# Ordering of the output-weight loads, and the off-chip staging of R's diagonal blocks split off to ScalarE's DMA queue with its own semaphore

A Trainium2 kernel in raw Bass, reviewed for correctness before it was run.

## The reference

~~~python
import numpy as np
import jax
import jax.numpy as jnp
def _softmax(x, axis=-1):
    return jax.nn.softmax(x, axis=axis)
def _gelu(x):
    return jax.nn.gelu(x, approximate=True)
def _silu(x):
    return jax.nn.silu(x)
def _sigmoid(x):
    return jax.nn.sigmoid(x)
def _layernorm(x, axis=-1, eps=1e-05):
    m = jnp.mean(x, axis=axis, keepdims=True)
    v = jnp.var(x, axis=axis, keepdims=True)
    return (x - m) / jnp.sqrt(v + eps)
def _scatter_add(tgt, idx, src, axis=0):
    return tgt.at[idx].add(src)
def _segment_sum(src, seg, n):
    return jax.ops.segment_sum(src, seg, n)
kernel_name = 'mk_prb_d1_jaxref_r8_8d8976'
def setup_inputs(seed: int=0):
    np.random.seed(seed)
    _w = jnp.asarray
    def _L0_attn_setup():
        import jax, jax.numpy as jnp
        import numpy as np
        B, T, DM, H, DH = (4, 256, 128, 16, 64)
        DI = H * DH
        CLIP = 1.0
        LN_EPS = 1e-05
        key = jax.random.key(seed)
        ks = jax.random.split(key, 9)
        def xav(k, shape):
            lim = float(np.sqrt(6.0 / (shape[0] + shape[1])))
            return jax.random.uniform(k, shape, jnp.float32, -lim, lim)
        def kai(k, shape):
            lim = float(1.0 / np.sqrt(shape[1]))
            return jax.random.uniform(k, shape, jnp.float32, -lim, lim)
        return {'x': jax.random.normal(ks[0], (B, T, DM), jnp.float32), 'Wq': xav(ks[1], (DI, DM)), 'Wk': xav(ks[2], (DI, DM)), 'Wv': xav(ks[3], (DI, DM)), 'Wa': kai(ks[4], (DI, DM)), 'ba': jnp.full((DI,), 3.0, jnp.float32), 'Wb': kai(ks[5], (H, DM)), 'bb': jnp.zeros((H,), jnp.float32), 'Wg': kai(ks[6], (H, DM)), 'bg': jnp.zeros((H,), jnp.float32), 'WaR': kai(ks[7], (DI, DM)), 'baR': jnp.full((DI,), 3.0, jnp.float32), 'Wo': xav(ks[8], (DM, DI)), 'ln_w': jnp.ones((DM,), jnp.float32), 'ln_b': jnp.zeros((DM,), jnp.float32)}
    _L0_attn_in = _L0_attn_setup()
    def _L0_ffn_setup():
        import jax, jax.numpy as jnp
        import numpy as np
        D_IN, D_HID = (128, 512)
        def _ternary(key, shape):
            return jax.random.randint(key, shape, -1, 2).astype(jnp.float32)
        def _tlin(x, w, s):
            return jnp.einsum('bsi,oi->bso', x, w) * s
        key = jax.random.key(seed)
        ks = jax.random.split(key, 12)
        inv = lambda fan: 1.0 / np.sqrt(fan).astype(np.float32)
        return {'x': jax.random.normal(ks[0], (4, 256, D_IN), dtype=jnp.float32), 'w1_w': _ternary(ks[1], (D_HID, D_IN)), 'w1_s': jax.random.uniform(ks[2], (D_HID,), dtype=jnp.float32) * inv(D_IN), 'w2_w': _ternary(ks[3], (D_HID, D_IN)), 'w2_s': jax.random.uniform(ks[4], (D_HID,), dtype=jnp.float32) * inv(D_IN), 'h1_w': _ternary(ks[5], (D_HID, D_HID)), 'h1_s': jax.random.uniform(ks[6], (D_HID,), dtype=jnp.float32) * inv(D_HID), 'h2_w': _ternary(ks[7], (D_HID, D_HID)), 'h2_s': jax.random.uniform(ks[8], (D_HID,), dtype=jnp.float32) * inv(D_HID), 'w3_w': _ternary(ks[9], (D_IN, D_HID)), 'w3_s': jax.random.uniform(ks[10], (D_IN,), dtype=jnp.float32) * inv(D_HID)}
    _L0_ffn_in = _L0_ffn_setup()
    _d = {'L0_attn_x': _L0_attn_in['x'], 'L0_attn_Wq': _L0_attn_in['Wq'], 'L0_attn_Wk': _L0_attn_in['Wk'], 'L0_attn_Wv': _L0_attn_in['Wv'], 'L0_attn_Wa': _L0_attn_in['Wa'], 'L0_attn_ba': _L0_attn_in['ba'], 'L0_attn_Wb': _L0_attn_in['Wb'], 'L0_attn_bb': _L0_attn_in['bb'], 'L0_attn_Wg': _L0_attn_in['Wg'], 'L0_attn_bg': _L0_attn_in['bg'], 'L0_attn_WaR': _L0_attn_in['WaR'], 'L0_attn_baR': _L0_attn_in['baR'], 'L0_attn_Wo': _L0_attn_in['Wo'], 'L0_attn_ln_w': _L0_attn_in['ln_w'], 'L0_attn_ln_b': _L0_attn_in['ln_b'], 'L0_ffn_w1_w': _L0_ffn_in['w1_w'], 'L0_ffn_w1_s': _L0_ffn_in['w1_s'], 'L0_ffn_w2_w': _L0_ffn_in['w2_w'], 'L0_ffn_w2_s': _L0_ffn_in['w2_s'], 'L0_ffn_h1_w': _L0_ffn_in['h1_w'], 'L0_ffn_h1_s': _L0_ffn_in['h1_s'], 'L0_ffn_h2_w': _L0_ffn_in['h2_w'], 'L0_ffn_h2_s': _L0_ffn_in['h2_s'], 'L0_ffn_w3_w': _L0_ffn_in['w3_w'], 'L0_ffn_w3_s': _L0_ffn_in['w3_s']}
    _x0 = _d['L0_attn_x']
    _d['L0_attn_x'] = jax.random.normal(jax.random.fold_in(jax.random.key(seed), 1), (16, 256, 128), dtype=_x0.dtype)
    del _x0
    return _d
def reference(L0_attn_x, L0_attn_Wq, L0_attn_Wk, L0_attn_Wv, L0_attn_Wa, L0_attn_ba, L0_attn_Wb, L0_attn_bb, L0_attn_Wg, L0_attn_bg, L0_attn_WaR, L0_attn_baR, L0_attn_Wo, L0_attn_ln_w, L0_attn_ln_b, L0_ffn_w1_w, L0_ffn_w1_s, L0_ffn_w2_w, L0_ffn_w2_s, L0_ffn_h1_w, L0_ffn_h1_s, L0_ffn_h2_w, L0_ffn_h2_s, L0_ffn_w3_w, L0_ffn_w3_s):
    def _L0_attn_ref(x, Wq, Wk, Wv, Wa, ba, Wb, bb, Wg, bg, WaR, baR, Wo, ln_w, ln_b):
        import jax, jax.numpy as jnp
        import numpy as np
        B, T, DM, H, DH = (4, 256, 128, 16, 64)
        DI = H * DH
        CLIP = 1.0
        LN_EPS = 1e-05
        Bs, Ts, _ = x.shape
        residual = x
        mu = jnp.mean(x, -1, keepdims=True)
        var = jnp.mean((x - mu) ** 2, -1, keepdims=True)
        xn = (x - mu) / jnp.sqrt(var + LN_EPS) * ln_w + ln_b
        q = (xn @ Wq.T).reshape(Bs, Ts, H, DH)
        k = (xn @ Wk.T).reshape(Bs, Ts, H, DH)
        v = (xn @ Wv.T).reshape(Bs, Ts, H, DH)
        alpha = jax.nn.sigmoid(xn @ Wa.T + ba).reshape(Bs, Ts, H, DH)
        aR = jax.nn.sigmoid(xn @ WaR.T + baR).reshape(Bs, Ts, H, DH)
        beta = jax.nn.sigmoid(xn @ Wb.T + bb)
        gamma = jax.nn.sigmoid(xn @ Wg.T + bg)
        tm = lambda a: jnp.moveaxis(a, 1, 0)
        xs = (tm(q), tm(k), tm(v), tm(alpha), tm(aR), tm(beta), tm(gamma))
        S0 = jnp.zeros((Bs, H, DH, DH), x.dtype)
        def step(carry, inp):
            S, R = carry
            q_t, k_t, v_t, a_t, aR_t, b_t, g_t = inp
            kn = k_t / jnp.maximum(jnp.linalg.norm(k_t, axis=-1, keepdims=True), 1e-12)
            pred = jnp.einsum('bhji,bhj->bhi', S, kn)
            r = jnp.clip(v_t - pred, -CLIP, CLIP)
            S = a_t[..., None] * S
            kp = jnp.einsum('bhd,bhde->bhe', kn, S)
            S = S + b_t[..., None, None] * kn[..., None] * (v_t - kp)[..., None, :]
            o = jnp.einsum('bhji,bhj->bhi', S, q_t)
            R = aR_t[..., None] * R
            kpR = jnp.einsum('bhd,bhde->bhe', kn, R)
            R = R + g_t[..., None, None] * kn[..., None] * (r - kpR)[..., None, :]
            o = o + jnp.einsum('bhji,bhj->bhi', R, q_t)
            return ((S, R), o)
        _, os = jax.lax.scan(step, (S0, S0), xs)
        out = jnp.moveaxis(os, 0, 1).reshape(Bs, Ts, DI) @ Wo.T
        return out + residual
    def _L0_ffn_ref(x, w1_w, w1_s, w2_w, w2_s, h1_w, h1_s, h2_w, h2_s, w3_w, w3_s):
        import jax, jax.numpy as jnp
        import numpy as np
        D_IN, D_HID = (128, 512)
        def _ternary(key, shape):
            return jax.random.randint(key, shape, -1, 2).astype(jnp.float32)
        def _tlin(x, w, s):
            return jnp.einsum('bsi,oi->bso', x, w) * s
        h = jax.nn.silu(_tlin(x, w1_w, w1_s)) * _tlin(x, w2_w, w2_s)
        h = jax.nn.gelu(_tlin(h, h1_w, h1_s), approximate=False)
        h = jax.nn.gelu(_tlin(h, h2_w, h2_s), approximate=False)
        return _tlin(h, w3_w, w3_s)
    x = L0_attn_x
    xn = _layernorm(x, axis=-1)
    x = x + _L0_attn_ref(xn, L0_attn_Wq, L0_attn_Wk, L0_attn_Wv, L0_attn_Wa, L0_attn_ba, L0_attn_Wb, L0_attn_bb, L0_attn_Wg, L0_attn_bg, L0_attn_WaR, L0_attn_baR, L0_attn_Wo, L0_attn_ln_w, L0_attn_ln_b) + _L0_ffn_ref(xn, L0_ffn_w1_w, L0_ffn_w1_s, L0_ffn_w2_w, L0_ffn_w2_s, L0_ffn_h1_w, L0_ffn_h1_s, L0_ffn_h2_w, L0_ffn_h2_s, L0_ffn_w3_w, L0_ffn_w3_s)
    return x
_drawn_inputs = setup_inputs
def setup_inputs(seed=0):
    import zlib
    import numpy as np
    out = dict(_drawn_inputs(seed))
    spreads = {'L0_attn_ba': (3.0, 0.2),
     'L0_attn_bb': (0.0, 0.1),
     'L0_attn_bg': (0.0, 0.1),
     'L0_attn_baR': (3.0, 0.2),
     'L0_attn_ln_w': (1.0, 0.2),
     'L0_attn_ln_b': (0.0, 0.1)}
    factors = {}
    for name, (base, spread) in spreads.items():
        noise = np.random.default_rng([zlib.crc32(name.encode()), seed]).standard_normal(out[name].shape)
        drawn = base * np.exp(spread * noise) if base else spread * noise
        out[name] = jnp.asarray(drawn.astype(out[name].dtype))
    for name, factor in factors.items():
        out[name] = (out[name] * factor).astype(out[name].dtype)
    return out
~~~

## The kernel before

This version failed with a semaphore race:

~~~text
SemaphoreRace: PE (I-38449) waits for semaphore $133 wo_loaded >= 1008, which can be met by SP (I-2251) (incremented it to 1008) and also by SP (I-2253) (incremented it to 1024): on hardware the wait may pass after either.
~~~

Parts that the change does not touch are left out, as marked.

~~~python
import math
from contextlib import ExitStack
import numpy as np
import concourse.bass as bass
from concourse import mybir
F32 = mybir.dt.float32
I32 = mybir.dt.int32
ALU = mybir.AluOpType
ACT = mybir.ActivationFunctionType
AX = mybir.AxisListType
P = 128
B, T, DM = 16, 256, 128
H, DH = 16, 64
DI = H * DH
HID = 512
NBLK = B * T // P
QD = H // 4
NQ = B * QD
LAST = NQ - 1
C = 64
NCH = T // C
SUB = 32
MID = SUB // 2 - 1
BASE = 16
NM = 2 * NCH * 2
RING = 4
EPS = 1e-5
NORM_MIN2 = 1e-24
NORM_SHIFT = 20
EXP_MAX = 180.0
FFN_TOK = 512
GROUPS = B * T // FFN_TOK
LANE_STEPS = 2 * (BASE - 1) + 1
OPS = 6
WCOLS = 5 * 256
KF_S, QF_S, KP_S, KF_R, QF_R = range(5)
M_ID, M_BD, M_TRI, M_Z0, M_Z1 = 0, 128, 256, 448, 480
NCONST = 512
SEMAPHORES = {
    "ld_const": "constants loaded", "ld_x": "x loaded", "ld_ffn": "FFN weights and scales loaded",
    "ld_small": "norm's affine, beta's, gamma's and the decays' biases, beta's and gamma's weights loaded",
    "dve_link": "VectorE's last step of the norms", "x_ready": "centred rows", "xc_sq": "their squares",
    "stat_ready": "variances", "rstd_sq": "deviations", "xn_ready": "first norm", "norm_done": "second norm",
    "xnT_ps": "four norm tiles turned in PSUM", "xnT_sb": "they are in SBUF",
    "bg_ps": "512 tokens of beta's and gamma's products", "bg_ready": "beta and gamma of 512 tokens in SBUF",
    "bg_out": "their table in DRAM", "nba": "negated decay biases",
    "up_ps": "up and gate products of 128 hidden units", "silu_sb": "silu of the gate", "h1_sb": "hidden layer 1",
    "g1_ps": "products of layer 2", "g1_sb": "their gelu", "g2_ps": "products of layer 3", "g2_sb": "their gelu",
    "down_ps": "down products", "down_used": "they are scaled", "ffn_added": "acc holds them (one more than groups)",
    "acc_init": "acc starts as x + norm(x)", "acc_out": "acc in DRAM",
    "zeroed": "GpSimd's zeros", "ready": "buffers of attention hold their zeros (VectorE, GpSimd)",
    "x_zeroed": "x_dram holds zeros",
    "w_loaded": "projection weights", "wo_loaded": "rows of Wo", "beta_in": "beta and gamma of the quad on all partitions (2 DMAs)",
    "k_ps": "k in PSUM", "q_ps": "q in PSUM", "a_ps": "S's decay gate in PSUM", "n2_ps": "squared norms", "r_ps": "R's decay gate in PSUM",
    "v_ps": "v in PSUM, tokens on partitions", "k_sq": "squares of k", "q_sb": "q in SBUF", "ea_sb": "exp(-z) of S", "er_sb": "exp(-z) of R",
    "cl_s": "S's held in range", "cl_r": "R's held in range", "ls_sb": "log decays of S", "lr_sb": "log decays of R",
    "n2_cl": "squared norms held above the floor", "rn_ln": "their logarithms", "rn_sb": "one over the norms",
    "kn": "normed k", "cum": "running sums of log decays within a chunk (2)", "dm": "sums from the anchors",
    "dfar": "first halves' sums from the second anchor, and second anchor to chunk's end", "vt_sb": "v in SBUF",
    "e_rel": "decays from the anchor", "e_k": "decays to the anchor", "e_full": "decays from the chunk's begin, and of the chunk",
    "kb": "k times beta and gamma", "kdiag": "K^ of the own half", "kfar": "K^ of the first half for the second",
    "kk": "k's operands", "kq": "all operands of the products", "kf": "k against the state", "ea1": "one over S's gate", "kfull": "operands against the state",
    "kend": "k decayed to the chunk's end", "kT_ps": "turned in PSUM (2)", "kT_sb": "turned in SBUF (2)",
    "pr_ps": "products in PSUM (6 a quad)", "pr_sb": "masked in SBUF (6 a quad)",
    "n_out": "N's diagonal blocks in DRAM (8 DMAs a quad)", "n_in": "one block a lane (2 DMAs)",
    "lane_step": "GpSimd's steps of the substitution (LANE_STEPS a quad)",
    "x_out": "inverses of 16 in DRAM (2 DMAs)", "x_in": "on their blocks (4 DMAs)", "zt": "turned",
    "nx0": "N X in PSUM, level 0", "p0_sb": "negated in SBUF", "zd0": "times Z in PSUM", "z0": "Z's 32-blocks complete",
    "xc": "turned", "nx1": "N X in PSUM, level 1", "p1_sb": "negated in SBUF", "zd1": "times Z in PSUM", "z1": "Z complete",
    "sw_ps": "what S foretells (3)", "sw_sb": "right-hand side (3)", "sy_ps": "solved (4)", "sy_sb": "in SBUF (4)",
    "ss_ps": "S's update (3)", "ss_sb": "S after the chunk (3)", "sp_ps": "predictions (4)", "sr_sub": "v less prediction (4)", "r_sb": "clipped (4)",
    "rw_ps": "what R foretells (3)", "rw_sb": "right-hand side (3)", "ry_ps": "solved (4)", "ry_sb": "in SBUF (4)",
    "rs_ps": "R's update (3)", "rs_sb": "R after the chunk (3)", "o_ps": "outputs in PSUM", "o_sb": "in SBUF",
    "out_ps": "output projection in PSUM", "acc_in": "the batch's rows of acc in SBUF", "acc_add": "projection added", "stored": "output in DRAM",
}
def constant_tiles():
    r = np.arange(P)[:, None]
    c = np.arange(P)[None, :]
    out = np.zeros((P, NCONST), np.float32)
    out[:, M_ID:M_ID + P] = r == c
    out[:, M_BD:M_BD + P] = (r // DH) == (c // DH)
    s, t = r % C, np.arange(C)[None, :]
    for kind, strict in enumerate((1, 0, 1)):
        out[:, M_TRI + kind * C:M_TRI + (kind + 1) * C] = s + strict <= t
    for i in range(2):
        out[:, M_Z0 + i * BASE:M_Z0 + (i + 1) * BASE] = (r // SUB % 2 == i) & (r % SUB < BASE)
    out[:, M_Z1:M_Z1 + SUB] = r % C < SUB
    return out
def delta_rule_layer(nc, x, win, woT, wbg_in, bbg_in, nb_in, lnw, lnb,
                     w1T, w2T, h1T, h2T, w3T, s1, s2, sh1, sh2, s3, consts, out):
    ctx = ExitStack()
    with ctx:
        def sb(name, cols, dt=F32, rows=P):
            return ctx.enter_context(nc.sbuf_tensor(name, [rows, cols], dt))
        bank = [ctx.enter_context(nc.psum_tensor(f"bank{i}", [P, 512], F32)) for i in range(8)]
        s = {name: ctx.enter_context(nc.semaphore(name)) for name in SEMAPHORES}
        cst = sb("cst", NCONST)
        small = sb("small", 3)
        xhT = sb("xhT", B * T)
        nba = sb("nba", 4 * QD)
        lnp = sb("lnp", 2)
        bbg = sb("bbg", 1)
        wbg = sb("wbg", 2 * H)
        ident = cst[:, M_ID:M_ID + P]
        def v3(ap, a):
            return ap.rearrange("p (a c) -> p a c", a=a)
        def v4(ap, a, b):
            return ap.rearrange("p (a b c) -> p a b c", a=a, b=b)
        block = ctx.enter_context(nc.Block())
        with ExitStack() as pa:
            def sa(name, cols):
                return pa.enter_context(nc.sbuf_tensor(name, [P, cols], F32))
# ... lines 113 to 130 left out
        with ExitStack() as pb:
            def sbb(name, cols, rows=P):
                return pb.enter_context(nc.sbuf_tensor(name, [rows, cols], F32))
            def ring(name, n, cols):
                return [sbb(f"{name}{i}", cols) for i in range(n)]
            wt = sbb("wt", WCOLS)
            wo = ring("wo", 2, 2 * DM)
# ... lines 138 to 155 left out
            KQF = ring("KQF", RING, 5 * 2 * (T - C))
# ... lines 157 to 159 left out
            AS = ring("AS", 3, NCH * 2 * 3 * C)
            AR = ring("AR", 3, NCH * 2 * 2 * C)
# ... lines 162 to 165 left out
            XF = sbb("XF", NM * C)
# ... lines 167 to 179 left out
        n_dram = nc.dram_tensor("n_dram", (2, 4, NM, SUB, SUB), F32).ap()
        x_dram = nc.dram_tensor("x_dram", (2, 4, NM, SUB, SUB), F32).ap()
        beta_dram = nc.dram_tensor("beta_dram", (2 * H, B * T), F32).ap()
        acc_dram = nc.dram_tensor("acc_dram", (P, B * T), F32).ap()
        PA0, PA1, PR0, PR1, IV, SB, RB, OB = bank
        hd = [slice(h * DH, (h + 1) * DH) for h in range(2)]
        def kqf(n, kind, p, c):
            o = (kind * 2 + p) * (T - C) + (c - 1) * C
            return KQF[n % RING][:, o:o + C]
        def prod(n, y, c, p, kind):
            o = ((c * 2 + p) * (3 - y) + kind) * C
            return (AS, AR)[y][n % 3][:, o:o + C]
        def zf(n, y, c, p):
            m = y * 2 * NCH + c * 2 + p
            return Zf[n % 2][:, m * C:(m + 1) * C]
        def pc(t, p):
            return t[:, p * DH:(p + 1) * DH]
        def on(n):
            return 0 <= n <= LAST
        def need(eng, name, value):
            if value > 0:
                eng.wait_ge(s[name], value)
        @block.sync
        def _(sp):
            sp.dma_start(xa[:, :].rearrange("p (n m) -> p n m", n=NBLK), x.rearrange("(n p) m -> p n m", p=P)).then_inc(s["ld_x"], 16)
            sp.dma_start(cst[:, :], consts).then_inc(s["ld_const"], 16)
            sp.dma_start(lnp[:, 0:1], lnw).then_inc(s["ld_small"], 16)
            sp.dma_start(lnp[:, 1:2], lnb).then_inc(s["ld_small"], 16)
            sp.dma_start(wbg[:, :], wbg_in).then_inc(s["ld_small"], 16)
            sp.dma_start(bbg[0:2 * H, :], bbg_in).then_inc(s["ld_small"], 16)
            sp.dma_start(nba[:, :], nb_in).then_inc(s["ld_small"], 16)
            sp.dma_start(w1[:, :], w1T).then_inc(s["ld_ffn"], 16)
            sp.dma_start(w2[:, :], w2T).then_inc(s["ld_ffn"], 16)
            sp.dma_start(v3(hw1[:, :], 4), h1T.rearrange("(k p) n -> p k n", p=P)).then_inc(s["ld_ffn"], 16)
            sp.dma_start(v3(hw2[:, :], 4), h2T.rearrange("(k p) n -> p k n", p=P)).then_inc(s["ld_ffn"], 16)
            sp.dma_start(v3(w3[:, :], 4), w3T.rearrange("(k p) n -> p k n", p=P)).then_inc(s["ld_ffn"], 16)
            for i, w in enumerate((s1, s2, sh1, sh2)):
                sp.dma_start(sc[:, 4 * i:4 * i + 4], w).then_inc(s["ld_ffn"], 16)
            sp.dma_start(s3b[:, :], s3.partition_broadcast(P)).then_inc(s["ld_ffn"], 16)
            sp.wait_ge(s["bg_ready"], 8)
            sp.dma_start(beta_dram, btab[0:2 * H, :]).then_inc(s["bg_out"], 16)
            sp.wait_ge(s["ffn_added"], GROUPS + 1)
            sp.dma_start(acc_dram, acc[:, :]).then_inc(s["acc_out"], 16)
            sp.wait_ge(s["bg_out"], 16)
            sp.wait_ge(s["ready"], 2)
            sp.dma_start(x_dram.rearrange("r e m a b -> (r e m) (a b)"), XF[:, :]).then_inc(s["x_zeroed"], 16)
            def load_weights(n):
                need(sp, "v_ps", n)
                sp.dma_start(wt[:, :], win[(n % QD) * P:(n % QD + 1) * P, :]).then_inc(s["w_loaded"], 16)
            def load_beta(n):
                need(sp, "kb", n)
                for h in range(2):
                    src = beta_dram.rearrange("(g h r) t -> g h r t", g=QD, h=2)[n % QD, h][:, (n // QD) * T:(n // QD + 1) * T]
                    sp.dma_start(v3(beta[hd[h], :], 4), src.partition_broadcast(DH)).then_inc(s["beta_in"], 16)
            def load_wo(n):
                need(sp, "out_ps", n - 1)
                sp.dma_start(v3(wo[n % 2][:, :], 2), woT[(n % QD) * 2 * P:(n % QD + 1) * 2 * P, :].rearrange("(p r) m -> r p m", p=2)).then_inc(s["wo_loaded"], 16)
            def lanes_out(n):
                need(sp, "lane_step", (n + 1) * LANE_STEPS)
                need(sp, "x_in", (n - 1) * 4 * 16)
                if n == 0:
                    sp.wait_ge(s["x_zeroed"], 16)
                half_lanes = 4 * NM
                for j in range(2):
                    blk = slice(j * BASE, (j + 1) * BASE)
                    sp.dma_start(x_dram[n % 2].rearrange("e m a b -> (e m) a b")[:, blk, blk],
                                 v3(lane_x[j * half_lanes:(j + 1) * half_lanes, :], BASE)).then_inc(s["x_out"], 16)
                need(sp, "x_out", (n + 1) * 2 * 16)
                need(sp, "nx0", n)
                need(sp, "zt", n)
                for e in range(4):
                    i = e % 2
                    sp.dma_start(v3(XF[e * SUB:(e + 1) * SUB, :], NM)[:, :, i * SUB:(i + 1) * SUB],
                                 x_dram[n % 2, e].rearrange("m a b -> a m b")).then_inc(s["x_in"], 16)
            def blocks_out(n, y):
                need(sp, "pr_sb", OPS * n + (NCH, OPS)[y])
                if y == 0:
                    need(sp, "n_in", (n - 1) * 2 * 16)
                for e in range(4):
                    quad, cols = slice(e * SUB, (e + 1) * SUB), slice(e % 2 * SUB, (e % 2 + 1) * SUB)
                    src = (AS, AR)[y][n % 3][quad, :].rearrange("p (m k t) -> p m k t", m=2 * NCH, t=C)[:, :, 0, cols]
                    sp.dma_start(n_dram[n % 2, e, y * 2 * NCH:(y + 1) * 2 * NCH].rearrange("m s t -> s m t"), src).then_inc(s["n_out"], 16)
            def lanes_in(n):
                need(sp, "n_out", (n + 1) * 8 * 16)
                need(sp, "lane_step", n * LANE_STEPS)
                half_lanes = 4 * NM
                for j in range(2):
                    blk = slice(j * BASE, (j + 1) * BASE)
                    sp.dma_start(v3(lane_n[j * half_lanes:(j + 1) * half_lanes, :], BASE),
                                 n_dram[n % 2].rearrange("e m s t -> (e m) s t")[:, blk, blk]).then_inc(s["n_in"], 16)
            def load_acc(b):
                need(sp, "acc_out", 16)
                need(sp, "stored", (b - 1) * 16)
                sp.dma_start(rows[b % 2][:, :], acc_dram[:, b * T:(b + 1) * T]).then_inc(s["acc_in"], 16)
            def store_acc(b):
                need(sp, "acc_add", QD * (b + 1))
                sp.dma_start(out[b * T:(b + 1) * T, :].rearrange("(n p) m -> p n m", p=P), v3(rows[b % 2][:, :], 2)).then_inc(s["stored"], 16)
            def body(k):
                if on(k + 1):
                    lanes_out(k + 1)
                if on(k):
                    load_wo(k)
                    if k % QD == 0:
                        load_acc(k // QD)
                if on(k + 2):
                    blocks_out(k + 2, 0)
                    blocks_out(k + 2, 1)
                    lanes_in(k + 2)
                if on(k + 4):
                    load_weights(k + 4)
                    load_beta(k + 4)
                if on(k - 1) and (k - 1) % QD == QD - 1:
                    store_acc((k - 1) // QD)
            load_weights(0)
            load_beta(0)
            for k in range(-3, LAST + 2):
                body(k)
            sp.wait_ge(s["stored"], B * 16)
        @block.tensor
        def _(pe):
            pe.wait_ge(s["ld_const"], 16)
            for norm, (src, sem, val) in enumerate(((xc, s["xn_ready"], 1), (sq, s["norm_done"], 1))):
                pe.wait_ge(sem, val)
                for gr in range(8):
                    if norm:
                        pe.wait_ge(s["xnT_sb"], gr + 1)
                    for j in range(4):
                        n = 4 * gr + j
                        ins = pe.transpose(bank[gr][:, j * P:(j + 1) * P], src[:, n * P:(n + 1) * P], ident)
                    ins.then_inc(s["xnT_ps"], 1)
            pe.wait_ge(s["xnT_sb"], 16)
            pe.wait_ge(s["ld_small"], 16 * 5)
            for n in range(8):
                pe.matmul(bank[n][0:2 * H, :], wbg[:, :], xhT[:, n * 512:(n + 1) * 512], start=True, stop=True).then_inc(s["bg_ps"], 1)
            pe.wait_ge(s["ld_ffn"], 16 * 10)
            pe.wait_ge(s["bg_ready"], 8)
            with pe.Fori(0, GROUPS) as gi:
                for o in range(4):
                    if o >= 2:
                        pe.wait_ge(s["h1_sb"], gi * 4 + (o - 1))
                    pe.matmul(bank[2 * (o % 2)][:, :], w1[:, o * P:(o + 1) * P], xnT[:, bass.ds(gi * FFN_TOK, FFN_TOK)], start=True, stop=True)
                    pe.matmul(bank[2 * (o % 2) + 1][:, :], w2[:, o * P:(o + 1) * P], xnT[:, bass.ds(gi * FFN_TOK, FFN_TOK)], start=True, stop=True).then_inc(s["up_ps"], 1)
                for o in range(4):
                    if o == 0:
                        pe.wait_ge(s["ffn_added"], gi + 1)
                    if o >= 2:
                        pe.wait_ge(s["g1_sb"], gi * 4 + (o - 1))
                    for k in range(4):
                        if o == 0:
# ... lines 329 to 375 left out
            def project_v(n):
                need(pe, "n2_cl", n + 1)
                for c in range(NCH):
                    for h in range(2):
                        ins = pe.matmul(PA1[hd[h], c * P:(c + 1) * P], xh(n)[:, c * C:(c + 1) * C], wt[:, 4 * 256 + h * P:4 * 256 + (h + 1) * P],
# ... lines 381 to 392 left out
            def products(n, g):
                y, chunks = (0, (g,)) if g < NCH else (1, (2 * (g - NCH), 2 * (g - NCH) + 1))
                kinds, kq_first = (3, 0) if y == 0 else (2, 3)
                dst = (PR0, PR1)[g % 2]
                need(pe, "kq", n + 1)
                need(pe, "kdiag", n + 1)
                need(pe, "kfar", n + 1)
                need(pe, "pr_sb", OPS * n + g - 1)
                for ci, c in enumerate(chunks):
                    for p in range(2):
                        m = (y * 2 + p) * NCH + c
                        o = (ci * 2 + p) * kinds * C
                        for i in range(2):
# ... lines 406 to 410 left out
            def level0_nx(n):
                need(pe, "x_in", (n + 1) * 4 * 16)
                need(pe, "pr_sb", OPS * (n + 1))
                need(pe, "z1", n)
                need(pe, "acc_add", n - 1)
                for y in range(2):
                    for c in range(NCH):
                        for p in range(2):
                            m = y * 2 * NCH + c * 2 + p
                            for e in range(4):
                                r = slice(e * SUB, (e + 1) * SUB)
                                ins = pe.matmul(IV[r, m * BASE:(m + 1) * BASE], prod(n, y, c, p, 0)[r, e % 2 * SUB:(e % 2 + 1) * SUB],
                                                XF[r, m * C + e % 2 * SUB:m * C + e % 2 * SUB + BASE], start=True, stop=True)
                ins.then_inc(s["nx0"], 1)
            def level0_zd(n):
                need(pe, "p0_sb", n + 1)
                need(pe, "zt", n + 1)
                for m in range(NM):
                    for e in range(4):
                        r = slice(e * SUB, (e + 1) * SUB)
                        o = m * C + e % 2 * SUB + BASE
                        ins = pe.matmul(IV[e * SUB:e * SUB + BASE, 256 + m * BASE:256 + (m + 1) * BASE], P0[r, m * BASE:(m + 1) * BASE],
                                        Zf[n % 2][r, o:o + BASE], start=True, stop=True)
                ins.then_inc(s["zd0"], 1)
            def level1_nx(n):
                need(pe, "xc", n + 1)
                for y in range(2):
                    for c in range(NCH):
                        for p in range(2):
                            m = y * 2 * NCH + c * 2 + p
                            for h in range(2):
                                r, t = slice(h * C, h * C + SUB), slice(h * C + SUB, (h + 1) * C)
                                ins = pe.matmul(IV[t, m * SUB:(m + 1) * SUB], prod(n, y, c, p, 0)[r, SUB:C], Xc[r, m * SUB:(m + 1) * SUB],
                                                start=True, stop=True)
                ins.then_inc(s["nx1"], 1)
            def level1_zd(n):
                need(pe, "p1_sb", n + 1)
                for m in range(NM):
                    for h in range(2):
                        r, t = slice(h * C, h * C + SUB), slice(h * C + SUB, (h + 1) * C)
                        ins = pe.matmul(IV[r, m * SUB:(m + 1) * SUB], P1[t, m * SUB:(m + 1) * SUB], Zf[n % 2][t, m * C + SUB:(m + 1) * C],
                                        start=True, stop=True)
# ... lines 453 to 546 left out
            def project_out(n):
                need(pe, "o_sb", n + 1)
                need(pe, "wo_loaded", (n + 1) * 16)
                need(pe, "z1", min(n + 2, NQ))
                need(pe, "acc_add", n)
# ... lines 552 to 639 left out
            for k in range(-3, LAST + 2):
                body(k)
        @block.vector
        def _(dve):
            chain = [0]
# ... lines 645 to 656 left out
            mean, var, std, rstd = (st[:, i * NBLK:(i + 1) * NBLK] for i in range(4))
            for i, (src, cen, dst) in enumerate(((xa, xc, xc), (xc, sq, sq))):
                link(dve.tensor_reduce(mean, n3(src), axis=AX.X, op=ALU.add))
                link(dve.tensor_scalar(mean, mean, 1.0 / DM, None, ALU.mult))
                dve.tensor_tensor(n3(cen), n3(src), bc(mean), ALU.subtract).then_inc(s["x_ready"], 1)
                dve.wait_ge(s["x_ready"], i + 1)
                dve.wait_ge(s["xc_sq"], i + 1)
# ... lines 664 to 688 left out
            dve.memset(rst[:, :], 1.0)
            for t in AS + AR:
                dve.memset(t[:, :], 0.0)
            dve.drain().then_inc(s["zeroed"], 1)
# ... lines 693 to 711 left out
            def running_sums(n, y):
                need(dve, ("ls_sb", "lr_sb")[y], n + 1)
                if y == 0:
                    need(dve, "e_full", n)
                    need(dve, "dfar", n)
                o = slice(y * 2 * T, (y + 1) * 2 * T)
                dve.tensor_tensor_scan(cum[:, o], rst[:, :], dk[:, o], 0.0, ALU.mult, ALU.add).then_inc(s["cum"], 1)
            def from_anchors(n):
# ... lines 720 to 730 left out
            def own_half(n):
                need(dve, "e_k", n + 1)
                need(dve, "kb", n + 1)
                need(dve, "pr_ps", OPS * n)
                need(dve, "kend", n)
                dve.tensor_tensor(v4(Kt[:, :], NM, 3)[:, :, 0:3:2, :], v4(ek[:, 0:4 * T], NM, 2), v4(kb[:, :], NM, 2), ALU.mult).then_inc(s["kdiag"], 1)
            def operands_k(n):
                need(dve, "e_rel", n + 1)
                need(dve, "kn", n + 1)
                need(dve, "pr_ps", OPS * n)
                dve.tensor_tensor(v3(kq[:, :], 5)[:, 0:4:3, :], v3(erel[:, :], 2), both(kn), ALU.mult).then_inc(s["kk"], 1)
            def operands_q(n):
# ... lines 743 to 748 left out
            def mask_products(n, g):
                need(dve, "pr_ps", OPS * n + g + 1)
                src = (PR0, PR1)[g % 2]
                if g < NCH:
                    dst, kinds, reps = AS[n % 3][:, g * 6 * C:(g + 1) * 6 * C], 3, 2
                else:
                    dst, kinds, reps = AR[n % 3][:, (g - NCH) * 8 * C:(g - NCH + 1) * 8 * C], 2, 4
                mask = cst[:, M_TRI:M_TRI + kinds * C].bitcast(I32).unsqueeze(1).to_broadcast([P, reps, kinds * C])
                dve.copy_predicated(v3(dst, reps), mask, v3(src[:, 0:reps * kinds * C], reps)).then_inc(s["pr_sb"], 1)
            def turn_inverse(n):
                need(dve, "x_in", (n + 1) * 4 * 16)
                need(dve, "ry_ps", 4 * (n - 1))
                dve.transpose(Zf[n % 2][:, :], XF[:, :]).then_inc(s["zt"], 1)
            def level0(n):
                need(dve, "zd0", n + 1)
                need(dve, "zt", n + 1)
                mask = v3(cst[:, M_Z0:M_Z0 + SUB].bitcast(I32), 2).unsqueeze(1).to_broadcast([P, NM, 2, BASE])
                src = v3(IV[:, 256:512], NM).unsqueeze(2).to_broadcast([P, NM, 2, BASE])
                zv = Zf[n % 2][:, :].rearrange("p (m i e t) -> p m i e t", m=NM, i=2, e=2)[:, :, :, 1, :]
                dve.copy_predicated(zv, mask, src).then_inc(s["z0"], 1)
            def turn_level0(n):
                need(dve, "z0", n + 1)
# ... lines 771 to 779 left out
            def s_state(n, c):
# ... lines 781 to 783 left out
                else:
                    need(dve, "ss_sb", 3 * n + c)
                    need(dve, "e_full", n + 1)
                    for p in range(2):
                        ins = dve.scalar_tensor_tensor(out=pc(Sst[(c + 1) % 2], p), in0=pc(Sst[c % 2], p), scalar=dec[n % RING][:, p * NCH + c:p * NCH + c + 1],
                                                       in1=SB[:, 2 * P + p * DH:2 * P + (p + 1) * DH], op0=ALU.mult, op1=ALU.add)
                    ins.then_inc(s["ss_sb"], 1)
# ... lines 791 to 799 left out
            def r_state(n, c):
# ... lines 801 to 803 left out
                else:
                    need(dve, "rs_sb", 3 * n + c)
                    for p in range(2):
                        o = (2 + p) * NCH + c
                        ins = dve.scalar_tensor_tensor(out=pc(Rst[(c + 1) % 2], p), in0=pc(Rst[c % 2], p), scalar=dec[n % RING][:, o:o + 1],
                                                       in1=RB[:, 2 * P + p * DH:2 * P + (p + 1) * DH], op0=ALU.mult, op1=ALU.add)
# ... lines 810 to 891 left out
            for k in range(-3, LAST + 2):
                body(k)
        @block.gpsimd
        def _(pool):
            def far(n):
# ... lines 897 to 919 left out
            def far_half(n):
                need(pool, "e_k", n + 1)
                need(pool, "kb", n + 1)
                need(pool, "pr_ps", OPS * n)
                need(pool, "kend", n)
                pool.tensor_tensor(v3(Kt[:, :], NM)[:, :, SUB:2 * SUB], v3(ek[:, 4 * T:6 * T], NM), v3(kb[:, :], NM)[:, :, 0:SUB], ALU.mult).then_inc(s["kfar"], 1)
            def to_end(n):
                need(pool, "kdiag", n + 1)
                need(pool, "kfar", n + 1)
                need(pool, "kT_ps", 2 * n)
                pool.tensor_tensor(v4(kend[:, :], 4, 3), v4(Kt[:, :], 4, NCH)[:, :, 0:3, SUB:],
                                   v3(ek[:, 6 * T:], 4)[:, :, 0:3].unsqueeze(3).to_broadcast([P, 4, 3, C]), ALU.mult).then_inc(s["kend"], 1)
            def small_inverses(n):
                L = P
                done = n * LANE_STEPS
                need(pool, "x_out", n * 2 * 16)
                pool.tensor_copy(lane_x[:, :], lane_id[:, :]).then_inc(s["lane_step"], 1)
                need(pool, "n_in", (n + 1) * 2 * 16)
                xv = v3(lane_x[:, :], BASE)
                for m in range(BASE - 1):
# ... lines 940 to 963 left out
            for k in range(-3, LAST + 2):
                body(k)
        @block.scalar
        def _(act):
            def stats(i, src, dst):
                act.wait_ge(s["x_ready"], i + 1)
                act.activation(dst[:, :], src[:, :], ACT.Square).then_inc(s["xc_sq"], 1)
                act.wait_ge(s["stat_ready"], i + 1)
                act.activation(st[:, 2 * NBLK:3 * NBLK], st[:, NBLK:2 * NBLK], ACT.Sqrt, bias=small[:, 2:3]).then_inc(s["rstd_sq"], 1)
# ... lines 973 to 1012 left out
                    col = (n % QD) * 4 + y * 2 + p
                    ins = act.activation(ea[:, (y * 2 + p) * T:(y * 2 + p + 1) * T], PA1[:, p * T:(p + 1) * T], ACT.Exp, scale=-1.0, bias=nba[:, col:col + 1])
                ins.then_inc(s[("ea_sb", "er_sb")[y]], 1)
            def log_decay(n, y):
                need(act, ("cl_s", "cl_r")[y], n + 1)
                o = slice(y * 2 * T, (y + 1) * 2 * T)
                act.activation(dk[:, o], ea[:, o], ACT.Ln, bias=small[:, 0:1]).then_inc(s[("ls_sb", "lr_sb")[y]], 1)
            def norms(n):
                need(act, "n2_cl", n + 1)
                act.activation(n2[:, :], n2[:, :], ACT.Ln, scale=float(2 ** NORM_SHIFT)).then_inc(s["rn_ln"], 1)
                need(act, "rn_ln", n + 1)
                act.activation(n2[:, :], n2[:, :], ACT.Exp, scale=-0.5, bias=small[:, 1:2]).then_inc(s["rn_sb"], 1)
            def copy_v(n):
                need(act, "v_ps", n + 1)
                need(act, "sr_sub", 4 * (n - RING + 1))
                act.activation(vt[n % RING][:, :], PA1[:, :], ACT.Copy).then_inc(s["vt_sb"], 1)
            def from_begin(n):
                need(act, "cum", 2 * n + 2)
                need(act, "kfull", n)
                need(act, "rs_sb", 3 * (n - RING + 1))
                act.activation(dec[n % RING][:, :], v3(cum[:, :], NM)[:, :, C - 1], ACT.Exp, scale=-1.0)
                act.activation(v3(efull[:, :], 4), v3(cum[:, :], 4)[:, :, C:], ACT.Exp, scale=-1.0).then_inc(s["e_full"], 1)
            def from_anchor(n):
                need(act, "dm", n + 1)
                need(act, "kq", n)
                act.activation(erel[:, :], dk[:, 0:4 * T], ACT.Exp, scale=-1.0).then_inc(s["e_rel"], 1)
            def to_anchor(n):
                need(act, "dfar", n + 1)
                need(act, "kdiag", n)
                need(act, "kend", n)
                act.activation(ek[:, :], dk[:, :], ACT.Exp).then_inc(s["e_k"], 1)
            def copy_kend(n):
                need(act, "rs_ps", 3 * (n - RING + 1))
                for y in range(2):
                    need(act, "kT_ps", 2 * n + y + 1)
                    act.activation(kendT[n % RING][:, y * 2 * (T - C):(y + 1) * 2 * (T - C)], (PA0, PA1)[y][:, 0:2 * (T - C)], ACT.Copy).then_inc(s["kT_sb"], 1)
            def level0(n):
                need(act, "nx0", n + 1)
                act.activation(P0[:, :], IV[:, 0:NM * BASE], ACT.Copy, scale=-1.0).then_inc(s["p0_sb"], 1)
            def level1(n):
                need(act, "nx1", n + 1)
                act.activation(P1[:, :], IV[:, :], ACT.Copy, scale=-1.0).then_inc(s["p1_sb"], 1)
            def s_solved(n, c):
                need(act, "sy_ps", 4 * n + c + 1)
                act.activation(yS[c % 2][:, :], SB[:, P:2 * P], ACT.Copy).then_inc(s["sy_sb"], 1)
            def r_solved(n, c):
                need(act, "ry_ps", 4 * n + c + 1)
                act.activation(yR[c % 2][:, :], RB[:, P:2 * P], ACT.Copy).then_inc(s["ry_sb"], 1)
            def copy_out(n):
                need(act, "o_ps", n + 1)
                need(act, "out_ps", n)
                act.activation(oS[:, :].rearrange("p (r c t) -> p c r t", r=2, c=NCH), v4(OB[:, :], NCH, 2), ACT.Copy).then_inc(s["o_sb"], 1)
            def body(k):
                a, b, l, d, e = on(k + 3), on(k + 2), on(k + 1), on(k), on(k - 1)
                if a:
                    squares(k + 3)
                if e:
                    copy_out(k - 1)
                if a:
                    copy_q(k + 3)
                if d:
                    s_solved(k, 0)
                if a:
                    gate(k + 3, 0)
                    gate(k + 3, 1)
                if d:
                    r_solved(k, 0)
                if a:
                    log_decay(k + 3, 0)
                    log_decay(k + 3, 1)
                if d:
                    s_solved(k, 1)
                if a:
                    norms(k + 3)
                    from_begin(k + 3)
                if d:
                    r_solved(k, 1)
                if a:
                    from_anchor(k + 3)
                if d:
                    s_solved(k, 2)
                if a:
                    to_anchor(k + 3)
                    copy_v(k + 3)
                if l:
                    level0(k + 1)
                if d:
                    r_solved(k, 2)
                if b:
                    copy_kend(k + 2)
                if d:
                    s_solved(k, 3)
                if l:
                    level1(k + 1)
                if d:
                    r_solved(k, 3)
            for k in range(-3, LAST + 2):
                body(k)
def kernel(**inputs):
    import concourse.bacc as _bacc
    from concourse import mybir as _mybir
    from concourse.bass_utils import run_bass_kernel_spmd as _run
    a = {k.removeprefix("L0_"): np.asarray(w) for k, w in inputs.items()}
    arrays = {
        "x": a["attn_x"].reshape(B * T, DM),
        "win": np.concatenate(
            [a[f"attn_{w}"].reshape(QD, 4 * DH, DM).transpose(0, 2, 1) for w in ("Wq", "Wk", "Wa", "WaR")]
            + [a["attn_Wv"].reshape(QD, 2, 2, DH, DM).transpose(0, 4, 2, 1, 3).reshape(QD, DM, 4 * DH)], axis=2).reshape(QD * DM, WCOLS),
        "woT": a["attn_Wo"].T,
        "wbg": np.stack([a["attn_Wb"], a["attn_Wg"]]).reshape(2, QD, 2, 2, DM).transpose(4, 1, 3, 0, 2).reshape(DM, 2 * H),
        "bbg": np.stack([a["attn_bb"], a["attn_bg"]]).reshape(2, QD, 2, 2).transpose(1, 3, 0, 2).reshape(2 * H, 1),
        "nb": np.stack([a["attn_ba"].reshape(QD, 2, P), a["attn_baR"].reshape(QD, 2, P)], axis=1).transpose(3, 0, 1, 2).reshape(P, 4 * QD),
        "lnw": a["attn_ln_w"].reshape(DM, 1), "lnb": a["attn_ln_b"].reshape(DM, 1),
        "w1T": a["ffn_w1_w"].T, "w2T": a["ffn_w2_w"].T, "h1T": a["ffn_h1_w"].T, "h2T": a["ffn_h2_w"].T,
        "w3T": a["ffn_w3_w"].T,
        **{n: a[k].reshape(HID // P, P).T for n, k in (("s1", "ffn_w1_s"), ("s2", "ffn_w2_s"), ("sh1", "ffn_h1_s"), ("sh2", "ffn_h2_s"))},
        "s3": a["ffn_w3_s"],
        "consts": constant_tiles().reshape(P, NCONST),
    }
    nc = _bacc.Bacc("TRN2", target_bir_lowering=False, num_devices=1)
    feed, args = {}, []
    for name, w in arrays.items():
        w = np.ascontiguousarray(w)
        feed[f"in_{name}"] = w
        args.append(nc.dram_tensor(f"in_{name}", w.shape, _mybir.dt.from_np(w.dtype), kind="ExternalInput").ap())
    out = nc.dram_tensor("out_y", (B * T, DM), F32, kind="ExternalOutput").ap()
# ... lines 1139 to 1142 left out
~~~

## The change

The change makes each load of Wo wait for the previous one, so that two loads never count on `wo_loaded` at once. It also splits the export of N's 32x32 diagonal blocks. SP keeps S's four DMAs a quad, while ScalarE issues R's four on its own queue and counts them on a new semaphore, `n_out_r`. `lanes_in` waits for both counts before it reads the blocks' 16x16 diagonal blocks back one per lane, so the two halves leave in parallel.

~~~diff
--- before.py
+++ after.py
@@ -61,9 +61,9 @@
     "kb": "k times beta and gamma", "kdiag": "K^ of the own half", "kfar": "K^ of the first half for the second",
     "kk": "k's operands", "kq": "all operands of the products", "kf": "k against the state", "ea1": "one over S's gate", "kfull": "operands against the state",
     "kend": "k decayed to the chunk's end", "kT_ps": "turned in PSUM (2)", "kT_sb": "turned in SBUF (2)",
     "pr_ps": "products in PSUM (6 a quad)", "pr_sb": "masked in SBUF (6 a quad)",
-    "n_out": "N's diagonal blocks in DRAM (8 DMAs a quad)", "n_in": "one block a lane (2 DMAs)",
+    "n_out": "N's diagonal blocks of S in DRAM (4 DMAs a quad)", "n_out_r": "R's (4 DMAs)", "n_in": "one block a lane (2 DMAs)",
     "lane_step": "GpSimd's steps of the substitution (LANE_STEPS a quad)",
     "x_out": "inverses of 16 in DRAM (2 DMAs)", "x_in": "on their blocks (4 DMAs)", "zt": "turned",
     "nx0": "N X in PSUM, level 0", "p0_sb": "negated in SBUF", "zd0": "times Z in PSUM", "z0": "Z's 32-blocks complete",
     "xc": "turned", "nx1": "N X in PSUM, level 1", "p1_sb": "negated in SBUF", "zd1": "times Z in PSUM", "z1": "Z complete",
@@ -232,8 +232,9 @@
                     src = beta_dram.rearrange("(g h r) t -> g h r t", g=QD, h=2)[n % QD, h][:, (n // QD) * T:(n // QD + 1) * T]
                     sp.dma_start(v3(beta[hd[h], :], 4), src.partition_broadcast(DH)).then_inc(s["beta_in"], 16)
             def load_wo(n):
                 need(sp, "out_ps", n - 1)
+                need(sp, "wo_loaded", n * 16)
                 sp.dma_start(v3(wo[n % 2][:, :], 2), woT[(n % QD) * 2 * P:(n % QD + 1) * 2 * P, :].rearrange("(p r) m -> r p m", p=2)).then_inc(s["wo_loaded"], 16)
             def lanes_out(n):
                 need(sp, "lane_step", (n + 1) * LANE_STEPS)
                 need(sp, "x_in", (n - 1) * 4 * 16)
@@ -250,18 +251,18 @@
                 for e in range(4):
                     i = e % 2
                     sp.dma_start(v3(XF[e * SUB:(e + 1) * SUB, :], NM)[:, :, i * SUB:(i + 1) * SUB],
                                  x_dram[n % 2, e].rearrange("m a b -> a m b")).then_inc(s["x_in"], 16)
-            def blocks_out(n, y):
-                need(sp, "pr_sb", OPS * n + (NCH, OPS)[y])
-                if y == 0:
-                    need(sp, "n_in", (n - 1) * 2 * 16)
+            def blocks_out(n):
+                need(sp, "pr_sb", OPS * n + NCH)
+                need(sp, "n_in", (n - 1) * 2 * 16)
                 for e in range(4):
                     quad, cols = slice(e * SUB, (e + 1) * SUB), slice(e % 2 * SUB, (e % 2 + 1) * SUB)
-                    src = (AS, AR)[y][n % 3][quad, :].rearrange("p (m k t) -> p m k t", m=2 * NCH, t=C)[:, :, 0, cols]
-                    sp.dma_start(n_dram[n % 2, e, y * 2 * NCH:(y + 1) * 2 * NCH].rearrange("m s t -> s m t"), src).then_inc(s["n_out"], 16)
+                    src = AS[n % 3][quad, :].rearrange("p (m k t) -> p m k t", m=2 * NCH, t=C)[:, :, 0, cols]
+                    sp.dma_start(n_dram[n % 2, e, 0:2 * NCH].rearrange("m s t -> s m t"), src).then_inc(s["n_out"], 16)
             def lanes_in(n):
-                need(sp, "n_out", (n + 1) * 8 * 16)
+                need(sp, "n_out", (n + 1) * 4 * 16)
+                need(sp, "n_out_r", (n + 1) * 4 * 16)
                 need(sp, "lane_step", n * LANE_STEPS)
                 half_lanes = 4 * NM
                 for j in range(2):
                     blk = slice(j * BASE, (j + 1) * BASE)
@@ -281,10 +282,9 @@
                     load_wo(k)
                     if k % QD == 0:
                         load_acc(k // QD)
                 if on(k + 2):
-                    blocks_out(k + 2, 0)
-                    blocks_out(k + 2, 1)
+                    blocks_out(k + 2)
                     lanes_in(k + 2)
                 if on(k + 4):
                     load_weights(k + 4)
                     load_beta(k + 4)
@@ -1051,8 +1051,15 @@
                 act.activation(P0[:, :], IV[:, 0:NM * BASE], ACT.Copy, scale=-1.0).then_inc(s["p0_sb"], 1)
             def level1(n):
                 need(act, "nx1", n + 1)
                 act.activation(P1[:, :], IV[:, :], ACT.Copy, scale=-1.0).then_inc(s["p1_sb"], 1)
+            def blocks_out(n):
+                need(act, "pr_sb", OPS * (n + 1))
+                need(act, "n_in", (n - 1) * 2 * 16)
+                for e in range(4):
+                    quad, cols = slice(e * SUB, (e + 1) * SUB), slice(e % 2 * SUB, (e % 2 + 1) * SUB)
+                    src = AR[n % 3][quad, :].rearrange("p (m k t) -> p m k t", m=2 * NCH, t=C)[:, :, 0, cols]
+                    act.dma_start(n_dram[n % 2, e, 2 * NCH:4 * NCH].rearrange("m s t -> s m t"), src).then_inc(s["n_out_r"], 16)
             def s_solved(n, c):
                 need(act, "sy_ps", 4 * n + c + 1)
                 act.activation(yS[c % 2][:, :], SB[:, P:2 * P], ACT.Copy).then_inc(s["sy_sb"], 1)
             def r_solved(n, c):
@@ -1086,8 +1093,10 @@
                     norms(k + 3)
                     from_begin(k + 3)
                 if d:
                     r_solved(k, 1)
+                if b:
+                    blocks_out(k + 2)
                 if a:
                     from_anchor(k + 3)
                 if d:
                     s_solved(k, 2)
~~~

## The check

The check is the build for the chip, then a run in the instruction-level simulator with its race detector on. The run must end, and the outputs must be finite and agree with the reference within bounds. The ways it can end:

A. it passes
B. a data race: two accesses to the same memory (SBUF, PSUM or DRAM) that nothing orders, a PSUM bank conflict among them
C. a semaphore race: a wait that different increments can meet, or an increment or clear that is not ordered with a wait and can change what the wait sees
D. deadlock or hang: instructions wait on each other for ever, whether the build finds the cycle, the simulator stops, or the run times out
E. NaN or inf turns up in an output or on the way
F. wrong values: finite, but they differ from the reference by more than the check allows
G. a read of memory that was never written or still holds another tile's data, or an access out of bounds
H. the build refuses the kernel: no space, an operand or instruction that the hardware rules do not allow, or a check of the builder such as low-precision accumulation
I. the chip stops the program with an error

## The review, before the run

**The reported race.** PE waits for `wo_loaded >= (n+1)*16`. In the old tail, `load_wo(62)` and `load_wo(63)` had only `out_ps` between them, so both could be in flight. Now `need(sp, "wo_loaded", n * 16)` stands before each issue. When SP waits for n*16, exactly n loads have been issued, so the wait has one meaning and load n starts after load n-1 has landed. Nothing SP does later is needed for that DMA to land, so no cycle arises. Closed for all 64 quads.

**`n_out` and `n_out_r` counts.** There are four DMAs of 16 a quad on each, and `lanes_in(n)` waits for (n+1)*64 on each. The final value is 4096, half of what `n_out` reached before. On `n_out`, SP's `blocks_out(n+1)` follows `lanes_in(n)` in program order, so that is safe.

**`n_out_r` across quads is the place of least trust.** The Trainium skill's DMA page (05, "DMA: Bandwidth & Descriptors") warns that two DMAs in flight on one semaphore can satisfy the earlier wait early. ScalarE's `blocks_out(n+1)` waits for `n_in >= n*32`, which proves only that `lanes_in(n-1)` finished. It does not prove that quad n's four DMAs did.
- In the steady state another chain closes this. SP issues `load_weights(k+4)` after `lanes_in(k+2)`. PE needs those weights for k of quad k+4, and `squares(k+4)` opens ScalarE's body k+1, before `blocks_out(k+3)`.
- The chain ends with the weights, at k = 59. For quads 62 and 63, `on(k + 4)` is false in body 60.
- There `blocks_out(63)` (body 61) is ordered after SP's wait for 4032 only if DVE's `turn_inverse(62)`, PE's `level0_nx(62)` or GpSimd's `small_inverses(62)` comes before the last mask of quad 63. Those bodies are not shown.
- In time the two groups are a whole quad apart, and SP takes its wait for 4032 long before the second group. The old `wo_loaded` pairs were equally free of a direct wait for n < 62, yet only the back-to-back pair was reported. That speaks for this pair passing.

**`n_in`.** `lanes_in(m-1)` needs `lane_step` from `small_inverses(m-2)`, which itself waited for `n_in`. ScalarE's new wait for (m-1)*32 is therefore unambiguous.

**`n_dram` reuse.** The slot is n % 2, and R writes m in 8..15 only, disjoint from SP's 0..7. The rewrite by quad n waits for `lanes_in(n-2)` on both engines. Safe.

**AR reuse.** `AR[n % 3]` is rewritten by quad n+3's masks. DVE passed `turn_inverse(n)` earlier, which follows `x_in`, `lane_step`, `n_in` and then `n_out_r` of quad n. Safe. The source itself is ordered by `pr_sb >= 6*(n+1)`.

**Deadlock.** ScalarE now stalls on all six masks of quad k+2 between `r_solved(k, 1)` and `from_anchor(k+3)`.
- This hangs if mask 5 stands behind DVE or PE work that needs `e_rel`, `e_k` or `sy_sb` of chunk 2.
- `operands_k(k+3)` and `own_half(k+3)` wait for `pr_ps >= 6*(k+3)`, and product 5 needs masks 0..3, so at least four masks precede them. Masks 4 and 5 naturally precede them too, but the body is hidden.
- SP's `lanes_in(k+2)` now waits on ScalarE's body k. What ScalarE needs up to that point comes from SP's earlier bodies, or from `lanes_out(k+1)`, which precedes it in body k. No cycle is visible.

**Shapes.** AR has 1024 columns, so m=8 and t=64 give k=2. Source and destination are both [32, 8, 32], and `2 * NCH:4 * NCH` equals the old slice for y=1. ScalarE may issue DMAs.

**Semaphores.** `wo_loaded` is $133 and the table's 34th entry, so 110 entries end near 210, under 256.

**Numerics.** No arithmetic changed, and every block of `n_dram` is still written before it is read.

Chances: A 0.64, B 0.04, C 0.17, D 0.09, E 0.01, F 0.03, G 0.01, H 0.01, I 0.00.

Forecast: A.

## The result

The version failed with a semaphore race.

~~~text
SemaphoreRace: Activation (I-55971) increments semaphore 174:n_out_r from 4032 to 4048 and is not ordered after SP (I-2014)'s wait for it >= 4032, which can be met by Activation (I-55927) (incremented it to 3984), Activation (I-55928) (incremented it to 4000), Activation (I-55929) (incremented it to 4016), Activation (I-55930) (incremented it to 4032) and also by Activation (I-55928) (incremented it to 4000), Activation (I-55929) (incremented it to 4016), Activation (I-55930) (incremented it to 4032) and this update: on hardware the wait may pass after either.
~~~

## The repair

A later version passed the same check. Against the failing version:

~~~diff
--- before.py
+++ after.py
@@ -1048,19 +1048,19 @@
                     act.activation(kendT[n % RING][:, y * 2 * (T - C):(y + 1) * 2 * (T - C)], (PA0, PA1)[y][:, 0:2 * (T - C)], ACT.Copy).then_inc(s["kT_sb"], 1)
             def level0(n):
                 need(act, "nx0", n + 1)
                 act.activation(P0[:, :], IV[:, 0:NM * BASE], ACT.Copy, scale=-1.0).then_inc(s["p0_sb"], 1)
             def level1(n):
                 need(act, "nx1", n + 1)
                 act.activation(P1[:, :], IV[:, :], ACT.Copy, scale=-1.0).then_inc(s["p1_sb"], 1)
             def blocks_out(n):
                 need(act, "pr_sb", OPS * (n + 1))
-                need(act, "n_in", (n - 1) * 2 * 16)
+                need(act, "n_in", n * 2 * 16)
                 for e in range(4):
                     quad, cols = slice(e * SUB, (e + 1) * SUB), slice(e % 2 * SUB, (e % 2 + 1) * SUB)
                     src = AR[n % 3][quad, :].rearrange("p (m k t) -> p m k t", m=2 * NCH, t=C)[:, :, 0, cols]
                     act.dma_start(n_dram[n % 2, e, 2 * NCH:4 * NCH].rearrange("m s t -> s m t"), src).then_inc(s["n_out_r"], 16)
             def s_solved(n, c):
                 need(act, "sy_ps", 4 * n + c + 1)
                 act.activation(yS[c % 2][:, :], SB[:, P:2 * P], ACT.Copy).then_inc(s["sy_sb"], 1)
             def r_solved(n, c):
                 need(act, "ry_ps", 4 * n + c + 1)
~~~

## Why

**The fault.** The change moved four DMAs a quad from SP to ScalarE and left their counting wait on SP. ScalarE's `blocks_out(n)` adds 4 x 16 = 64 to `n_out_r`. SP's `lanes_in(n)` waits for `need(sp, "n_out_r", (n + 1) * 4 * 16)`. The only wait in ScalarE's `blocks_out` that refers to SP's progress is `need(act, "n_in", (n - 1) * 2 * 16)`. `n_in` rises by 32 for each `lanes_in`, so this wait proves that `lanes_in(n-2)` has finished. That is enough for reuse of the slot `n_dram[n % 2]`. It says nothing of `lanes_in(n-1)`, whose wait on `n_out_r` is the one still open.

**The arithmetic.** 4032 = 63 * 64, so SP's wait is the one in `lanes_in(62)`. The increments to 3984, 4000, 4016 and 4032 are the four DMAs of quad 62, and 4032 to 4048 is the first DMA of quad 63. Before that DMA, `blocks_out(63)` waits for `n_in >= 62 * 32 = 1984`, which `lanes_in(61)` already satisfies. Only a count above 1984 would prove by `n_in` that SP had passed its wait; the full count of `lanes_in(62)` is 63 * 32 = 2016.

DMAs in flight together on one semaphore may land in any order. The count can therefore reach 4032 from quad 62's four DMAs. It can also do so from I-55928, I-55929, I-55930 and the new I-55971, with I-55927 still in flight. Those are the two sets in the message.

**Why quad 62.** SP issues `load_weights(k + 4)` after `lanes_in(k + 2)` in the same body. For quad n that is `load_weights(n+2)`, on which ScalarE's body n-1 appears to depend before it reaches `blocks_out(n+1)`. For n = 61 this loads quad 63's weights. For n = 62 there is no quad 64, so the chain ends, and the message names exactly that pair. The middle of this chain, PE's k projection and `squares`, lies in lines left out. The account fits the message but is not fully shown.

**Why the old form was safe here.** When SP issued all eight DMAs itself, `blocks_out(n+1)` came after `lanes_in(n)` in SP's own program order. The split removed that edge.

**The repair.** One line changes: `need(act, "n_in", n * 2 * 16)`. For quad 63 it asks for 2016, which needs both DMAs of `lanes_in(62)`. SP issues those after its wait for 4032, so I-55971's increment now follows the wait. The second set can no longer form, for any quad. This is a true ordering and not a silenced check. It still covers the slot reuse, being stricter than the old value.

No new cycle is visible in the printed code. `lanes_in(n-1)` waits for ScalarE's `blocks_out(n-1)`, which ScalarE issues before it reaches the new wait for quad n. The later version passed, so that run did not hang.

**Unrelated lines.** `need(sp, "wo_loaded", n * 16)` has no part in this failure. The repair keeps it, and `wo_loaded` is not reported again. The repair leaves the slices, the AR source and the `n_out` half unchanged.

**Not settled.** The evidence does not show which hidden waits order the earlier quads, or what the stricter wait costs in time.

## On a chip

Yes, in principle: the Trainium skill's page "DMA: Bandwidth & Descriptors" says that two DMAs in flight on one semaphore can let a wait pass before the earlier one has landed. By the code, `lanes_in(62)` could then read some of R's blocks in slot 0 of `n_dram` as quad 60 left them, and the inverses would be silently wrong. The two groups are issued about a quad apart, so it may be rare; no chip run is shown.

## The review in hindsight

The review named the exact place, the value 4032, quads 62 and 63, and the end of the weights chain, but forecast A. The step that went wrong is: "In time the two groups are a whole quad apart, and SP takes its wait for 4032 long before the second group." The message speaks of order, and distance in time is not order.

The support offered was "yet only the back-to-back pair was reported". That assumed closeness in time decided the earlier report. An equally good reading was that intervening waits ordered the earlier `wo_loaded` pairs and that none was left in the tail. The earlier report was also at quad 62: 1008 = 63 * 16. Here I-55930 and I-55971 are 41 numbers apart and were reported all the same.

The review rightly noted that hidden bodies might close the gap, and it could not check them. But no printed line ordered the pair: 1984 was asked for, which `lanes_in(61)` already meets, where the repair asks for 2016. That should have moved the forecast to C. Its findings on `wo_loaded`, slot reuse, shapes and deadlock agree with the later pass.

## What to carry to other kernels

When DMAs move to another engine while the wait on their count stays behind, the program order between that wait and the next group of increments is gone. Find the wait that replaces it, and check with numbers that it proves the consumer has passed its own wait, or that the earlier groups on that count have landed; a wait that only frees the buffer slot can be one group short. Trace the last trips separately, because orderings that come by way of prefetches end where the prefetches end. Distance in time closes nothing; look for the wait itself, and note that issuing two DMAs in program order does not order their landing.
